# A change to a kernel

A Trainium2 kernel in raw Bass. Each change is traced through the code before it is run; then its result is given, and at the end why.

## The inputs

From the reference program:

~~~python
kernel_name = 'mk_cond_seq_d1_seqx_r4_5a38b0'
_drawn_inputs = setup_inputs
def setup_inputs(seed: int=0):
    np.random.seed(seed)
    _w = jnp.asarray
    def _rec_inputs():
        import jax
        import jax.numpy as jnp
        _rk = jax.random.key(seed)
        x = -0.0003929 + 0.9999 * jax.random.normal(jax.random.fold_in(_rk, 1), (16, 256, 256), jnp.float32)
        _lenS = 256 - jax.random.randint(jax.random.fold_in(_rk, 7), (16,), 0, max(1, 256 // 4) + 1, jnp.int32)
        _lenS2 = 256 - jax.random.randint(jax.random.fold_in(_rk, 8), (16,), 0, max(1, 256 // 4) + 1, jnp.int32)
        cond_256 = -0.0209273 + 1.04763 * jax.random.normal(jax.random.fold_in(_rk, 11), (16, 64), jnp.float32)
        return (x, cond_256)
    x, cond_256 = _rec_inputs()
    def _L0_cond_setup():
        import jax, jax.numpy as jnp
        import numpy as np
        EPS = 1e-06
        def act_quant(x):
            scale = 127.0 / jnp.clip(jnp.max(jnp.abs(x), axis=-1, keepdims=True), 1e-05, None)
            return jnp.clip(jnp.round(x * scale), -128.0, 127.0) / scale
        def weight_quant(w):
            scale = 1.0 / jnp.clip(jnp.mean(jnp.abs(w)), 1e-05, None)
            return jnp.clip(jnp.round(w * scale), -1.0, 1.0) / scale
        key = jax.random.key(seed)
        k0, k1, k2, k3, k4 = jax.random.split(key, 5)
        B, S, D, FF, C = (4, 1024, 256, 1024, 64)
        return {'x': jax.random.normal(k0, (B, S, D), jnp.float32), 'cond': jax.random.normal(k1, (B, C), jnp.float32), 'norm_w': jax.random.normal(k2, (D, C), jnp.float32) * 0.02, 'up_w': jax.random.normal(k3, (2 * FF, D), jnp.float32) * 0.02, 'down_w': jax.random.normal(k4, (D, FF), jnp.float32) * 0.02}
    _L0_cond_all = _L0_cond_setup()
    _L0_cond_in = {k: v for k, v in _L0_cond_all.items() if k in ('norm_w', 'up_w', 'down_w')}
    del _L0_cond_all
    return {'x': x, 'cond_256': cond_256, 'L0_cond_norm_w': _L0_cond_in['norm_w'], 'L0_cond_up_w': _L0_cond_in['up_w'], 'L0_cond_down_w': _L0_cond_in['down_w']}
def setup_inputs(seed=0):
    import zlib
    import numpy as np
    out = dict(_drawn_inputs(seed))
    spreads = {}
    factors = {'cond_256': 8.0, 'L0_cond_norm_w': 8.0}
    for name, (base, spread) in spreads.items():
        noise = np.random.default_rng([zlib.crc32(name.encode()), seed]).standard_normal(out[name].shape)
        drawn = base * np.exp(spread * noise) if base else spread * noise
        out[name] = jnp.asarray(drawn.astype(out[name].dtype))
    for name, factor in factors.items():
        out[name] = (out[name] * factor).astype(out[name].dtype)
    return out
~~~

## The kernel

This version passes the check below.

~~~python
from contextlib import ExitStack
import concourse.bass as bass
from concourse import mybir
P = 128
F32 = mybir.dt.float32
F32R = mybir.dt.float32r
FP16 = mybir.dt.float16
BF16 = mybir.dt.bfloat16
I32 = mybir.dt.int32
ALU = mybir.AluOpType
ACT = mybir.ActivationFunctionType
AX = mybir.AxisListType
EPS = 1e-6
CLIP = 1e-5
QMAX = 127.0
ROUND = 1.5 * 2.0 ** 23
FP16_BIAS = 1536.0
ROUND_FP16 = ROUND + 0x6600
RSQRT_SEED = float(0x5F3759DF)
RSQRT_STEPS = 4
def gated_ffn(nc, x_rows, x_cols, cond_t, norm_t, up_t, down_t, out_rows):
    bodies, _, K, body_tokens = x_cols.shape
    batches, _, per_batch, D = x_rows.shape
    C = cond_t.shape[0]
    UP_BLOCKS, BLOCK = up_t.shape[1], up_t.shape[3]
    HALVES = UP_BLOCKS // 2
    FF = HALVES * BLOCK
    FCH = FF // P
    TILES = body_tokens // P
    ROWS = TILES // per_batch
    TOK = per_batch * P
    assert K * P == D and FCH * P == FF and bodies * ROWS == batches
    with ExitStack() as ctx:
        def sb(name, shape, dt):
            return ctx.enter_context(nc.sbuf_tensor(name, shape, dt))
        def psum(name, shape, dt):
            return ctx.enter_context(nc.psum_tensor(name, shape, dt))
        def sem(name):
            return ctx.enter_context(nc.semaphore(name))
        x_sb = sb("x_sb", [P, batches, per_batch, D], F32)
        xt_sb = sb("xt_sb", [P, bodies, K, body_tokens], F32)
        up_sb = sb("up_sb", [P, UP_BLOCKS, K, BLOCK], F32)
        down_sb = sb("down_sb", [P, FCH, D], F32)
        cond_sb = sb("cond_sb", [C, batches], F32)
        norm_sb = sb("norm_sb", [C, K, P], F32)
        up_hi = sb("up_hi", [P, UP_BLOCKS, K, BLOCK], F32R)
        up_lo = sb("up_lo", [P, UP_BLOCKS, K, BLOCK], F32R)
        xs_hi = sb("xs_hi", [P, ROWS, K, TOK], F32R)
        xs_lo = sb("xs_lo", [P, ROWS, K, TOK], F32R)
        down_round = sb("down_round", [P, FCH, D], F32)
        down_abs = sb("down_abs", [P, FCH, D], F32)
        down_q = sb("down_q", [P, FCH, D], BF16)
        h_q = sb("h_q", [P, 2, FCH, P], BF16)
        gelu = sb("gelu", [P, HALVES, BLOCK], F32)
        h = sb("h", [P, 2, FF], F32)
        h_round = sb("h_round", [P, 2, FF], F32)
        ident = sb("ident", [P, P], FP16)
        ones = sb("ones", [P, P], F32)
        round_bias = sb("round_bias", [P, 1], F32)
        scale_sb = sb("scale_sb", [P, K, batches], F32)
        square = sb("square", [P, TILES, D], F32)
        sumsq = sb("sumsq", [P, TILES], F32)
        ms = sb("ms", [P, TILES], F32)
        rs = sb("rs", [P, TILES], F32)
        rs_next = sb("rs_next", [P, TILES], F32)
        newton = sb("newton", [P, TILES], F32)
        absmax = sb("absmax", [P, HALVES], F32)
        rowmax = sb("rowmax", [P, 1], F32)
        clipped = sb("clipped", [P, 1], F32)
        inverse = sb("inverse", [P, 1], F32)
        quant = sb("quant", [P, 2], F32)
        dequant = sb("dequant", [P, 2], F32)
        down_sum = sb("down_sum", [P, 1], F32)
        down_mean = sb("down_mean", [P, 1], F32)
        down_scale = sb("down_scale", [P, 1], F32)
        down_factor = sb("down_factor", [P, 1], F32)
        gate_ps = [psum(f"gate_ps{c}", [P, BLOCK], F32) for c in range(HALVES)]
        val_ps = [psum(f"val_ps{c}", [P, BLOCK], F32) for c in range(HALVES)]
        turn_ps = [psum(f"turn_ps{n}", [P, FF], FP16) for n in range(2)]
        y_ps = [psum(f"y_ps{n}", [P, 512], F32) for n in range(2)]
        cond_loaded = sem("cond_loaded")
        up_loaded = [sem(f"up_loaded{n}") for n in range(UP_BLOCKS)]
        down_loaded = sem("down_loaded")
        xt_loaded = sem("xt_loaded")
        x_loaded = sem("x_loaded")
        stored = sem("stored")
        ident_zero = sem("ident_zero")
        ident_ready = sem("ident_ready")
        ones_ready = sem("ones_ready")
        bias_ready = sem("bias_ready")
        scale_ps_ready = sem("scale_ps_ready")
        scale_ready = sem("scale_ready")
        up_hi_ready = sem("up_hi_ready")
        up_lo_ready = sem("up_lo_ready")
        down_sum_ready = sem("down_sum_ready")
        down_sum_ps_ready = sem("down_sum_ps_ready")
        down_step = sem("down_step")
        down_q_ready = sem("down_q_ready")
        sumsq_ready = sem("sumsq_ready")
        newton_step = sem("newton_step")
        ms_ready = sem("ms_ready")
        rs_next_ready = sem("rs_next_ready")
        rs_ready = sem("rs_ready")
        xs_hi_ready = sem("xs_hi_ready")
        xs_ready = sem("xs_ready")
        gate_ready = sem("gate_ready")
        val_ready = sem("val_ready")
        gelu_ready = sem("gelu_ready")
        h_ready = sem("h_ready")
        absmax_ready = sem("absmax_ready")
        rowmax_ready = sem("rowmax_ready")
        clipped_ready = sem("clipped_ready")
        inverse_ready = sem("inverse_ready")
        quant_ready = sem("quant_ready")
        dequant_ready = sem("dequant_ready")
        round_ready = sem("round_ready")
        turned = sem("turned")
        h_q_ready = sem("h_q_ready")
        y_ready = sem("y_ready")
        y_done = sem("y_done")
        block = ctx.enter_context(nc.Block())
        @block.sync
        def _(sp):
            sp.dma_start(cond_sb[:, :], cond_t).then_inc(cond_loaded, 16)
            sp.dma_start(norm_sb[:, :, :], norm_t).then_inc(cond_loaded, 16)
            sp.dma_start(xt_sb[:, 0, :, :], x_cols[0]).then_inc(xt_loaded, 16)
            for n in range(UP_BLOCKS):
                sp.dma_start(up_sb[:, n, :, :], up_t[:, n, :, :]).then_inc(up_loaded[n], 16)
                if n == 0:
                    sp.dma_start(x_sb[:, 0:ROWS, :, :], x_rows[0:ROWS].rearrange("b p j d -> p b j d"))\
                        .then_inc(x_loaded, 16)
            sp.dma_start(down_sb[:, :, :], down_t).then_inc(down_loaded, 16)
            with sp.Fori(1, bodies) as i:
                sp.wait_ge(xt_loaded, 16 * i)
                sp.dma_start(xt_sb[:, bass.ds(i, 1), :, :].rearrange("p o k t -> p (o k t)"),
                             x_cols[bass.ds(i, 1)].rearrange("o p k t -> p (o k t)"))\
                    .then_inc(xt_loaded, 16)
                sp.wait_ge(x_loaded, 16 * i)
                sp.dma_start(x_sb[:, bass.ds(i * ROWS, ROWS), :, :],
                             x_rows[bass.ds(i * ROWS, ROWS)].rearrange("b p j d -> p b j d"))\
                    .then_inc(x_loaded, 16)
            with sp.Fori(0, batches) as b:
                sp.wait_ge(y_done, (b + 1) * per_batch)
                sp.dma_start(out_rows[bass.ds(b, 1)].rearrange("o p j d -> (o p) (j d)"),
                             x_sb[:, bass.ds(b, 1), :, :].rearrange("p o j d -> p (o j d)")).then_inc(stored, 16)
            sp.wait_ge(stored, 16 * batches)
        @block.gpsimd
        def _(pool):
            nc.gpsimd.memset(ones[:, :], 1.0).then_inc(ones_ready, 1)
            nc.gpsimd.memset(round_bias[:, :], ROUND_FP16).then_inc(bias_ready, 1)
            nc.gpsimd.memset(ident[:, :], 0.0).then_inc(ident_zero, 1)
            pool.wait_ge(ident_zero, 1)
            nc.gpsimd.affine_select(out=ident[:, :], in_=ident[:, :], compare_op=ALU.not_equal, fill=1.0,
                                    base=0, pattern=[[-1, P]], channel_multiplier=1).then_inc(ident_ready, 1)
        @block.tensor
        def _(pe):
            def parts(b_slot, j):
                tokens = slice((j % per_batch) * P, (j % per_batch + 1) * P)
                for k in range(K):
                    yield k, xs_hi[:, b_slot, k, tokens], up_hi
                    yield k, xs_hi[:, b_slot, k, tokens], up_lo
                    yield k, xs_lo[:, b_slot, k, tokens], up_hi
            def up_product(out, j, n, done):
                every = list(parts(j // per_batch, j))
                for m, (k, x_part, up_part) in enumerate(every):
                    mm = nc.tensor.matmul(out[:, :], x_part, up_part[:, n, k, :],
                                          start=(m == 0), stop=(m == len(every) - 1))
                mm.then_inc(done, 1)
            def gate_half(i, j, c, first):
                t = i * TILES + j
                if first and j == 0:
                    pe.wait_ge(up_hi_ready, 2 * c + 1)
                    pe.wait_ge(up_lo_ready, 2 * c + 1)
                else:
                    pe.wait_ge(gelu_ready, HALVES * (t - 1) + c + 1)
                up_product(gate_ps[c], j, 2 * c, gate_ready)
            def val_half(i, j, c, first):
                t = i * TILES + j
                if first and j == 0:
                    pe.wait_ge(up_hi_ready, 2 * c + 2)
                    pe.wait_ge(up_lo_ready, 2 * c + 2)
                else:
                    pe.wait_ge(h_ready, HALVES * (t - 1) + c + 1)
                up_product(val_ps[c], j, 2 * c + 1, val_ready)
            def turn(t, slot, reused):
                pe.wait_ge(round_ready, t + 1)
                if reused:
                    pe.wait_ge(h_q_ready, t - 1)
                low = h_round[:, slot, :].bitcast(FP16).rearrange("p (f two) -> p f two", two=2)[:, :, 0]
                for n in range(FCH):
                    mm = nc.tensor.transpose(turn_ps[slot][:, n * P:(n + 1) * P],
                                             low[:, n * P:(n + 1) * P], ident[:, :])
                mm.then_inc(turned, 1)
            def down_product(t, slot, reused):
                pe.wait_ge(h_q_ready, t + 1)
                if reused:
                    pe.wait_ge(y_done, t - 1)
                for n in range(FCH):
                    mm = nc.tensor.matmul(y_ps[slot][:, 0:D], h_q[:, slot, n, :], down_q[:, n, :],
                                          start=(n == 0), stop=(n == FCH - 1))
                mm.then_inc(y_ready, 1)
            def body(i, first):
                for j in range(TILES):
                    t = i * TILES + j
                    if j % per_batch == 0:
                        pe.wait_ge(xs_ready, i * ROWS + j // per_batch + 1)
                    gate_half(i, j, 0, first)
                    val_half(i, j, 0, first)
                    gate_half(i, j, 1, first)
                    if not (first and j == 0):
                        turn(t - 1, (j - 1) % 2, not (first and j < 3))
                    val_half(i, j, 1, first)
                    if not (first and j == 0):
                        down_product(t - 1, (j - 1) % 2, not (first and j < 3))
            pe.wait_ge(cond_loaded, 32)
            for k in range(K):
                mm = nc.tensor.matmul(y_ps[1][:, k * batches:(k + 1) * batches], norm_sb[:, k, :], cond_sb[:, :],
                                      start=True, stop=True)
            mm.then_inc(scale_ps_ready, 1)
            pe.wait_ge(ones_ready, 1)
            pe.wait_ge(ident_ready, 1)
            pe.wait_ge(down_sum_ready, 1)
            nc.tensor.matmul(y_ps[0][:, 0:1], ones[:, :], down_sum[:, :], start=True, stop=True)\
                .then_inc(down_sum_ps_ready, 1)
            body(0, True)
            with pe.Fori(1, bodies) as i:
                body(i, False)
            last = bodies * TILES - 1
            turn(last, last % 2, True)
            down_product(last, last % 2, True)
        @block.scalar
        def _(act):
            def sum_of_squares(i, j):
                row = x_sb[:, bass.ds(i * ROWS + j // per_batch, 1), j % per_batch, :]\
                    .rearrange("p o d -> p (o d)")
                nc.scalar.activation(square[:, j, :], row, ACT.Square,
                                     accum_out=sumsq[:, j:j + 1]).then_inc(sumsq_ready, 1)
            def gelu_half(i, j, c, first):
                t = i * TILES + j
                act.wait_ge(gate_ready, HALVES * t + c + 1)
                if j == 0 and c == 0:
                    act.wait_ge(rs_ready, i + 1)
                if not (first and j == 0):
                    act.wait_ge(h_ready, HALVES * (t - 1) + c + 1)
                nc.scalar.activation(gelu[:, c, :], gate_ps[c][:, :], ACT.Gelu,
                                     scale=rs[:, j:j + 1]).then_inc(gelu_ready, 1)
            def round_rows(t, slot, reused):
                act.wait_ge(quant_ready, t + 1)
                if reused:
                    act.wait_ge(turned, t - 1)
                nc.scalar.activation(h_round[:, slot, :], h[:, slot, :], ACT.Identity,
                                     scale=quant[:, slot:slot + 1], bias=round_bias[:, :])\
                    .then_inc(round_ready, 1)
            def body(i, first, last):
                for j in range(TILES):
                    t = i * TILES + j
                    if j == 0 and not last:
                        act.wait_ge(x_loaded, 16 * (i + 2))
                        act.wait_ge(ms_ready, i + 1)
                    gelu_half(i, j, 0, first)
                    if not (first and j == 0):
                        round_rows(t - 1, (j - 1) % 2, not (first and j < 3))
                    if not last:
                        sum_of_squares(i + 1, j)
                    gelu_half(i, j, 1, first)
            act.wait_ge(x_loaded, 16)
            for j in range(TILES):
                sum_of_squares(0, j)
            for n in range(UP_BLOCKS):
                act.wait_ge(up_loaded[n], 16)
                nc.scalar.activation(up_hi[:, n, :, :], up_sb[:, n, :, :], ACT.Copy).then_inc(up_hi_ready, 1)
            act.wait_ge(down_loaded, 16)
            nc.scalar.activation(down_abs[:, :, :], down_sb[:, :, :], ACT.Abs, accum_out=down_sum[:, :])\
                .then_inc(down_sum_ready, 1)
            act.wait_ge(bias_ready, 1)
            body(0, True, False)
            with act.Fori(1, bodies - 1) as i:
                body(i, False, False)
            body(bodies - 1, False, True)
            last = bodies * TILES - 1
            round_rows(last, last % 2, True)
        @block.vector
        def _(dve):
            def rsqrt(i):
                v, y = ms[:, :], rs_next[:, :]
                steps = 3 * RSQRT_STEPS
                dve.wait_ge(sumsq_ready, (i + 1) * TILES)
                nc.vector.tensor_scalar(v, sumsq[:, :], 1.0 / D, EPS, ALU.mult, ALU.add)\
                    .then_inc(ms_ready, 1)
                dve.wait_ge(ms_ready, i + 1)
                nc.vector.tensor_scalar(y.bitcast(I32), v.bitcast(I32), -0.5, RSQRT_SEED, ALU.mult, ALU.add)\
                    .then_inc(newton_step, 1)
                for n in range(RSQRT_STEPS):
                    dve.wait_ge(newton_step, i * steps + 3 * n + 1)
                    nc.vector.scalar_tensor_tensor(newton[:, :], y, -0.5, y, ALU.mult, ALU.mult)\
                        .then_inc(newton_step, 1)
                    dve.wait_ge(newton_step, i * steps + 3 * n + 2)
                    nc.vector.tensor_tensor(newton[:, :], newton[:, :], v, ALU.mult).then_inc(newton_step, 1)
                    dve.wait_ge(newton_step, i * steps + 3 * n + 3)
                    ins = nc.vector.scalar_tensor_tensor(y, newton[:, :], 1.5, y, ALU.add, ALU.mult)
                    if n < RSQRT_STEPS - 1:
                        ins.then_inc(newton_step, 1)
                    else:
                        ins.then_inc(rs_next_ready, 1)
            def next_rsqrt(i, reused):
                if reused:
                    dve.wait_ge(quant_ready, i * TILES)
                dve.wait_ge(rs_next_ready, i + 1)
                nc.vector.tensor_copy(rs[:, :], rs_next[:, :]).then_inc(rs_ready, 1)
            def scaled_parts(i, row, reused):
                b = i * ROWS + row
                if row == 0:
                    dve.wait_ge(xt_loaded, 16 * (i + 1))
                if reused:
                    dve.wait_ge(val_ready, (b - ROWS + 1) * per_batch * HALVES)
                tokens = slice(row * TOK, (row + 1) * TOK)
                for k in range(K):
                    xt = xt_sb[:, bass.ds(i, 1), k, tokens].rearrange("p o t -> p (o t)")
                    nc.vector.tensor_scalar(xs_hi[:, row, k, :], xt, scale_sb[:, k, bass.ds(b, 1)], None, ALU.mult)\
                        .then_inc(xs_hi_ready, 1)
                for k in range(K):
                    xt = xt_sb[:, bass.ds(i, 1), k, tokens].rearrange("p o t -> p (o t)")
                    dve.wait_ge(xs_hi_ready, b * K + k + 1)
                    ins = nc.vector.scalar_tensor_tensor(xs_lo[:, row, k, :], xt, scale_sb[:, k, bass.ds(b, 1)],
                                                         xs_hi[:, row, k, :].bitcast(F32), ALU.mult, ALU.subtract)
                ins.then_inc(xs_ready, 1)
            def h_half(i, j, c, first):
                t = i * TILES + j
                slot = j % 2
                columns = slice(c * BLOCK, (c + 1) * BLOCK)
                dve.wait_ge(val_ready, HALVES * t + c + 1)
                dve.wait_ge(gelu_ready, HALVES * t + c + 1)
                if c == 0 and not (first and j < 2):
                    dve.wait_ge(round_ready, t - 1)
                nc.vector.tensor_tensor(h[:, slot, columns], val_ps[c][:, :], gelu[:, c, :], ALU.mult)\
                    .then_inc(h_ready, 1)
                dve.wait_ge(h_ready, HALVES * t + c + 1)
                nc.vector.tensor_reduce(absmax[:, c:c + 1], h[:, slot, columns], AX.X, ALU.max,
                                        apply_absolute_value=True).then_inc(absmax_ready, 1)
            def row_factors(i, j):
                t = i * TILES + j
                slot = j % 2
                r = rs[:, j:j + 1]
                dve.wait_ge(absmax_ready, HALVES * (t + 1))
                nc.vector.tensor_scalar(rowmax[:, :], absmax[:, 0:1], absmax[:, 1:2], r, ALU.max, ALU.mult)\
                    .then_inc(rowmax_ready, 1)
                dve.wait_ge(rowmax_ready, t + 1)
                nc.vector.tensor_scalar(clipped[:, :], rowmax[:, :], CLIP, None, ALU.max).then_inc(clipped_ready, 1)
                dve.wait_ge(clipped_ready, t + 1)
                nc.vector.reciprocal(inverse[:, :], clipped[:, :]).then_inc(inverse_ready, 1)
                dve.wait_ge(inverse_ready, t + 1)
                nc.vector.tensor_scalar(quant[:, slot:slot + 1], inverse[:, :], r, QMAX, ALU.mult, ALU.mult)\
                    .then_inc(quant_ready, 1)
                nc.vector.tensor_scalar(dequant[:, slot:slot + 1], clipped[:, :], down_factor[:, :], None,
                                        ALU.mult).then_inc(dequant_ready, 1)
            def integers(t, slot, reused):
                dve.wait_ge(turned, t + 1)
                if reused:
                    dve.wait_ge(y_ready, t - 1)
                nc.vector.tensor_scalar(h_q[:, slot, :, :].rearrange("p n t -> p (n t)"), turn_ps[slot][:, :],
                                        -FP16_BIAS, None, ALU.add).then_inc(h_q_ready, 1)
            def result(i, j):
                t = i * TILES + j
                row = x_sb[:, bass.ds(i * ROWS + j // per_batch, 1), j % per_batch, :]\
                    .rearrange("p o d -> p (o d)")
                dve.wait_ge(y_ready, t + 1)
                dve.wait_ge(dequant_ready, t + 1)
                nc.vector.scalar_tensor_tensor(row, y_ps[j % 2][:, 0:D], dequant[:, j % 2:j % 2 + 1], row,
                                               ALU.mult, ALU.add).then_inc(y_done, 1)
            def before(i, j):
                return (i, j - 1) if j else (i - 1, TILES - 1)
            def body(i, first, last):
                for j in range(TILES):
                    t = i * TILES + j
                    h_half(i, j, 0, first)
                    if j == 0:
                        scaled_parts(i, 1, not first)
                    if j == per_batch and not last:
                        scaled_parts(i + 1, 0, True)
                    if not (first and j == 0):
                        integers(t - 1, (j - 1) % 2, not (first and j < 3))
                    if first and j == 0:
                        down_weights()
                    if j == TILES - 1 and not last:
                        rsqrt(i + 1)
                    h_half(i, j, 1, first)
                    row_factors(i, j)
                    if j == TILES - 1 and not last:
                        next_rsqrt(i + 1, True)
                    if not (first and j == 0):
                        result(*before(i, j))
            def down_weights():
                dve.wait_ge(down_sum_ps_ready, 1)
                nc.vector.tensor_scalar(down_mean[:, :], y_ps[0][:, 0:1], 1.0 / (FF * D), CLIP, ALU.mult, ALU.max)\
                    .then_inc(down_step, 1)
                dve.wait_ge(down_step, 1)
                nc.vector.tensor_scalar(down_factor[:, :], down_mean[:, :], 1.0 / QMAX, None, ALU.mult)\
                    .then_inc(down_step, 1)
                nc.vector.reciprocal(down_scale[:, :], down_mean[:, :]).then_inc(down_step, 1)
                dve.wait_ge(down_step, 3)
                dve.wait_ge(down_sum_ready, 1)
                nc.vector.tensor_scalar(down_round[:, :, :], down_sb[:, :, :], down_scale[:, :], 1.0,
                                        ALU.mult, ALU.min).then_inc(down_step, 1)
                dve.wait_ge(down_step, 4)
                nc.vector.tensor_scalar(down_round[:, :, :], down_round[:, :, :], -1.0, ROUND,
                                        ALU.max, ALU.add).then_inc(down_step, 1)
                dve.wait_ge(down_step, 5)
                nc.vector.tensor_scalar(down_q[:, :, :], down_round[:, :, :], -ROUND, None, ALU.add)\
                    .then_inc(down_q_ready, 1)
            dve.wait_ge(scale_ps_ready, 1)
            nc.vector.tensor_scalar(scale_sb[:, :, :].rearrange("p k b -> p (k b)"), y_ps[1][:, 0:K * batches],
                                    1.0, None, ALU.add).then_inc(scale_ready, 1)
            dve.wait_ge(scale_ready, 1)
            scaled_parts(0, 0, False)
            for n in range(UP_BLOCKS):
                dve.wait_ge(up_hi_ready, n + 1)
                nc.vector.tensor_tensor(up_lo[:, n, :, :], up_sb[:, n, :, :], up_hi[:, n, :, :].bitcast(F32),
                                        ALU.subtract).then_inc(up_lo_ready, 1)
                if n == 0:
                    rsqrt(0)
                    next_rsqrt(0, False)
            body(0, True, False)
            with dve.Fori(1, bodies - 1) as i:
                body(i, False, False)
            body(bodies - 1, False, True)
            last = bodies * TILES - 1
            integers(last, last % 2, True)
            result(bodies - 1, TILES - 1)
def kernel(x, cond_256, L0_cond_norm_w, L0_cond_up_w, L0_cond_down_w):
    import numpy as np
    import concourse.bacc as bacc
    from concourse.bass_utils import run_bass_kernel_spmd
    x, cond, norm_w, up_w, down_w = (np.asarray(a) for a in (x, cond_256, L0_cond_norm_w, L0_cond_up_w,
                                                             L0_cond_down_w))
    batches, seq, d = x.shape
    ff = down_w.shape[1]
    per_batch, k, half, body_rows = seq // P, d // P, ff // 2, 2
    x_rows = x.reshape(batches, P, per_batch, d)
    x_cols = x_rows.reshape(batches // body_rows, body_rows, P, per_batch, k, P).transpose(0, 5, 4, 1, 3, 2)
    x_cols = x_cols.reshape(batches // body_rows, P, k, body_rows * seq)
    up_t = up_w.reshape(2, 2, half, k, P)[::-1].transpose(4, 1, 0, 3, 2).reshape(P, 4, k, half)
    down_t = down_w.reshape(d, ff // P, P).transpose(2, 1, 0)
    norm_t = norm_w.reshape(k, P, -1).transpose(2, 0, 1)
    arrays = {"x_rows": x_rows, "x_cols": x_cols, "cond_t": cond.T, "norm_t": norm_t, "up_t": up_t,
              "down_t": down_t}
    arrays = {name: np.ascontiguousarray(a) for name, a in arrays.items()}
    nc = bacc.Bacc("TRN2", target_bir_lowering=False, num_devices=1)
    args = [nc.dram_tensor(name, a.shape, mybir.dt.from_np(a.dtype), kind="ExternalInput").ap()
            for name, a in arrays.items()]
    out = nc.dram_tensor("y_rows", x_rows.shape, F32, kind="ExternalOutput").ap()
    gated_ffn(nc, *args, out)
    r = run_bass_kernel_spmd(nc, [arrays], core_ids=[0])
    return r.results[0]["y_rows"].reshape(batches, seq, d)
~~~

## The check

Each version is built for the chip and then run in the instruction-level simulator with its race detector on. The run must end, and the outputs must be finite and agree with the reference within bounds. A version can fail by a data race, a semaphore race, a deadlock, NaN or inf, wrong values, a read of memory that it has not written, or a refusal by the build. The simulator fills memory that was never written with NaN and refuses most reads of bytes that still belong to an earlier tile. The race detector takes semaphore waits and drains, with what follows from them, as order. Queue order serves between TensorE's matmuls and transposes, except in the row-tile case below; on another engine it does not order a compute instruction's write after an earlier compute instruction's read, whatever the distance. It also counts as data races, when nothing orders them, two engines on one PSUM bank and 32-partition quadrant, reads included; two matmuls from different row tiles of one tiling mode into one bank and quadrant; and two Pool instructions in which different Q7 cores both read or both write the same 16 partitions, the cores being counted from each operand's start partition. A wait on an engine's compute instruction covers its earlier compute instructions. Most reads of SBUF or PSUM bytes last written under another tensor's name are refused, padding included.

## Change 1, to the kernel above

~~~diff
--- before.py
+++ after.py
@@ -4,7 +4,6 @@
 P = 128
 F32 = mybir.dt.float32
 F32R = mybir.dt.float32r
-FP16 = mybir.dt.float16
 BF16 = mybir.dt.bfloat16
 I32 = mybir.dt.int32
 ALU = mybir.AluOpType
@@ -14,8 +13,6 @@
 CLIP = 1e-5
 QMAX = 127.0
 ROUND = 1.5 * 2.0 ** 23
-FP16_BIAS = 1536.0
-ROUND_FP16 = ROUND + 0x6600
 RSQRT_SEED = float(0x5F3759DF)
 RSQRT_STEPS = 4
 def gated_ffn(nc, x_rows, x_cols, cond_t, norm_t, up_t, down_t, out_rows):
@@ -52,21 +49,21 @@
         down_q = sb("down_q", [P, FCH, D], BF16)
         h_q = sb("h_q", [P, 2, FCH, P], BF16)
         gelu = sb("gelu", [P, HALVES, BLOCK], F32)
-        h = sb("h", [P, 2, FF], F32)
+        h = sb("h", [P, 2, FF + 1], F32)
         h_round = sb("h_round", [P, 2, FF], F32)
-        ident = sb("ident", [P, P], FP16)
+        h_int = sb("h_int", [P, 2, FF], BF16)
+        scale_sb = sb("scale_sb", [P, K, batches], F32)
         ones = sb("ones", [P, P], F32)
         round_bias = sb("round_bias", [P, 1], F32)
-        scale_sb = sb("scale_sb", [P, K, batches], F32)
         square = sb("square", [P, TILES, D], F32)
         sumsq = sb("sumsq", [P, TILES], F32)
         ms = sb("ms", [P, TILES], F32)
         rs = sb("rs", [P, TILES], F32)
+        rs_quant = sb("rs_quant", [P, TILES], F32)
         rs_next = sb("rs_next", [P, TILES], F32)
         newton = sb("newton", [P, TILES], F32)
-        absmax = sb("absmax", [P, HALVES], F32)
-        rowmax = sb("rowmax", [P, 1], F32)
-        clipped = sb("clipped", [P, 1], F32)
+        absmax = sb("absmax", [P, 1], F32)
+        rowmax = sb("rowmax", [P, 2], F32)
         inverse = sb("inverse", [P, 1], F32)
         quant = sb("quant", [P, 2], F32)
         dequant = sb("dequant", [P, 2], F32)
@@ -76,7 +73,7 @@
         down_factor = sb("down_factor", [P, 1], F32)
         gate_ps = [psum(f"gate_ps{c}", [P, BLOCK], F32) for c in range(HALVES)]
         val_ps = [psum(f"val_ps{c}", [P, BLOCK], F32) for c in range(HALVES)]
-        turn_ps = [psum(f"turn_ps{n}", [P, FF], FP16) for n in range(2)]
+        setup_ps = psum("setup_ps", [P, 512], F32)
         y_ps = [psum(f"y_ps{n}", [P, 512], F32) for n in range(2)]
         cond_loaded = sem("cond_loaded")
         up_loaded = [sem(f"up_loaded{n}") for n in range(UP_BLOCKS)]
@@ -84,8 +81,8 @@
         xt_loaded = sem("xt_loaded")
         x_loaded = sem("x_loaded")
         stored = sem("stored")
-        ident_zero = sem("ident_zero")
-        ident_ready = sem("ident_ready")
+        sp_passed = sem("sp_passed")
+        pool_passed = sem("pool_passed")
         ones_ready = sem("ones_ready")
         bias_ready = sem("bias_ready")
         scale_ps_ready = sem("scale_ps_ready")
@@ -99,7 +96,6 @@
         sumsq_ready = sem("sumsq_ready")
         newton_step = sem("newton_step")
         ms_ready = sem("ms_ready")
-        rs_next_ready = sem("rs_next_ready")
         rs_ready = sem("rs_ready")
         xs_hi_ready = sem("xs_hi_ready")
         xs_ready = sem("xs_ready")
@@ -109,49 +105,106 @@
         h_ready = sem("h_ready")
         absmax_ready = sem("absmax_ready")
         rowmax_ready = sem("rowmax_ready")
-        clipped_ready = sem("clipped_ready")
         inverse_ready = sem("inverse_ready")
         quant_ready = sem("quant_ready")
         dequant_ready = sem("dequant_ready")
         round_ready = sem("round_ready")
-        turned = sem("turned")
-        h_q_ready = sem("h_q_ready")
+        h_int_ready = sem("h_int_ready")
+        turned = [sem(f"turned{n}") for n in range(2)]
         y_ready = sem("y_ready")
         y_done = sem("y_done")
         block = ctx.enter_context(nc.Block())
+        def wait_alone(engine, semaphore, value, passed):
+            engine.wait_ge(semaphore, value)
+            engine.sem_inc(passed, 1)
+        def of_slot(i, j):
+            return i * (TILES // 2) + j // 2
+        def before(i, j):
+            return (i, j - 1) if j >= 1 else (i - 1, j - 1 + TILES)
+        def two_before(i, j):
+            return before(*before(i, j))
         @block.sync
         def _(sp):
-            sp.dma_start(cond_sb[:, :], cond_t).then_inc(cond_loaded, 16)
-            sp.dma_start(norm_sb[:, :, :], norm_t).then_inc(cond_loaded, 16)
-            sp.dma_start(xt_sb[:, 0, :, :], x_cols[0]).then_inc(xt_loaded, 16)
-            for n in range(UP_BLOCKS):
-                sp.dma_start(up_sb[:, n, :, :], up_t[:, n, :, :]).then_inc(up_loaded[n], 16)
-                if n == 0:
-                    sp.dma_start(x_sb[:, 0:ROWS, :, :], x_rows[0:ROWS].rearrange("b p j d -> p b j d"))\
-                        .then_inc(x_loaded, 16)
-            sp.dma_start(down_sb[:, :, :], down_t).then_inc(down_loaded, 16)
-            with sp.Fori(1, bodies) as i:
-                sp.wait_ge(xt_loaded, 16 * i)
+            def load_body(i, other_loads):
+                if other_loads:
+                    sp.wait_ge(xt_loaded, 16 * i)
+                    sp.wait_ge(x_loaded, 16 * i)
                 sp.dma_start(xt_sb[:, bass.ds(i, 1), :, :].rearrange("p o k t -> p (o k t)"),
                              x_cols[bass.ds(i, 1)].rearrange("o p k t -> p (o k t)"))\
                     .then_inc(xt_loaded, 16)
-                sp.wait_ge(x_loaded, 16 * i)
                 sp.dma_start(x_sb[:, bass.ds(i * ROWS, ROWS), :, :],
                              x_rows[bass.ds(i * ROWS, ROWS)].rearrange("b p j d -> p b j d"))\
                     .then_inc(x_loaded, 16)
-            with sp.Fori(0, batches) as b:
+            def store_row(b):
                 sp.wait_ge(y_done, (b + 1) * per_batch)
                 sp.dma_start(out_rows[bass.ds(b, 1)].rearrange("o p j d -> (o p) (j d)"),
                              x_sb[:, bass.ds(b, 1), :, :].rearrange("p o j d -> p (o j d)")).then_inc(stored, 16)
+            def turn(t, slot, reused):
+                if reused:
+                    wait_alone(sp, y_ready, t - 1, sp_passed)
+                wait_alone(sp, h_int_ready, t + 1, sp_passed)
+                sp.dma_start_transpose(h_q[:, slot, :, :], h_int[:, slot, :]).then_inc(turned[slot], 16)
+            def body(i, first, load):
+                if load:
+                    load_body(i + 2, True)
+                for j in range(TILES):
+                    turn(i * TILES + j, j % 2, not (first and j < 2))
+                    if j % per_batch == 1 and not (first and j == 1):
+                        store_row(i * ROWS + j // per_batch - 1)
+            sp.dma_start(cond_sb[:, :], cond_t).then_inc(cond_loaded, 16)
+            sp.dma_start(norm_sb[:, :, :], norm_t).then_inc(cond_loaded, 16)
+            sp.dma_start(up_sb[:, 0, :, :], up_t[:, 0, :, :]).then_inc(up_loaded[0], 16)
+            load_body(0, False)
+            for n in range(1, UP_BLOCKS):
+                sp.dma_start(up_sb[:, n, :, :], up_t[:, n, :, :]).then_inc(up_loaded[n], 16)
+            sp.dma_start(down_sb[:, :, :], down_t).then_inc(down_loaded, 16)
+            load_body(1, True)
+            body(0, True, True)
+            with sp.Fori(1, bodies - 2) as i:
+                body(i, False, True)
+            body(bodies - 2, False, False)
+            body(bodies - 1, False, False)
+            store_row(batches - 1)
             sp.wait_ge(stored, 16 * batches)
         @block.gpsimd
         def _(pool):
+            def rsqrt(i):
+                v, y = ms[:, :], rs_next[:, :]
+                steps = 1 + 4 * RSQRT_STEPS
+                pool_wait(sumsq_ready, (i + 1) * TILES)
+                nc.gpsimd.tensor_scalar(v, sumsq[:, :], 1.0 / D, EPS, ALU.mult, ALU.add).then_inc(ms_ready, 1)
+                pool_wait(ms_ready, i + 1)
+                nc.gpsimd.tensor_scalar(y.bitcast(I32), v.bitcast(I32), -0.5, RSQRT_SEED, ALU.mult, ALU.add)\
+                    .then_inc(newton_step, 1)
+                for n in range(RSQRT_STEPS):
+                    at = i * steps + 4 * n
+                    pool_wait(newton_step, at + 1)
+                    nc.gpsimd.tensor_tensor(newton[:, :], y, y, ALU.mult).then_inc(newton_step, 1)
+                    pool_wait(newton_step, at + 2)
+                    nc.gpsimd.tensor_tensor(newton[:, :], newton[:, :], v, ALU.mult).then_inc(newton_step, 1)
+                    pool_wait(newton_step, at + 3)
+                    nc.gpsimd.tensor_scalar(newton[:, :], newton[:, :], -0.5, 1.5, ALU.mult, ALU.add)\
+                        .then_inc(newton_step, 1)
+                    pool_wait(newton_step, at + 4)
+                    nc.gpsimd.tensor_tensor(y, newton[:, :], y, ALU.mult).then_inc(newton_step, 1)
+                pool_wait(newton_step, (i + 1) * steps)
+            def use_rs(tiles):
+                nc.gpsimd.tensor_scalar(rs_quant[:, tiles], rs_next[:, tiles], QMAX, None, ALU.mult)\
+                    .then_inc(rs_ready, 1)
+                nc.gpsimd.tensor_copy(rs[:, tiles], rs_next[:, tiles]).then_inc(rs_ready, 1)
+            def pool_wait(semaphore, value):
+                wait_alone(pool, semaphore, value, pool_passed)
             nc.gpsimd.memset(ones[:, :], 1.0).then_inc(ones_ready, 1)
-            nc.gpsimd.memset(round_bias[:, :], ROUND_FP16).then_inc(bias_ready, 1)
-            nc.gpsimd.memset(ident[:, :], 0.0).then_inc(ident_zero, 1)
-            pool.wait_ge(ident_zero, 1)
-            nc.gpsimd.affine_select(out=ident[:, :], in_=ident[:, :], compare_op=ALU.not_equal, fill=1.0,
-                                    base=0, pattern=[[-1, P]], channel_multiplier=1).then_inc(ident_ready, 1)
+            nc.gpsimd.memset(round_bias[:, :], ROUND).then_inc(bias_ready, 1)
+            rsqrt(0)
+            use_rs(slice(0, TILES - 1))
+            use_rs(slice(TILES - 1, TILES))
+            with pool.Fori(1, bodies) as i:
+                rsqrt(i)
+                pool_wait(quant_ready, i * TILES - 1)
+                use_rs(slice(0, TILES - 1))
+                pool_wait(quant_ready, i * TILES)
+                use_rs(slice(TILES - 1, TILES))
         @block.tensor
         def _(pe):
             def parts(b_slot, j):
@@ -182,17 +235,9 @@
                 else:
                     pe.wait_ge(h_ready, HALVES * (t - 1) + c + 1)
                 up_product(val_ps[c], j, 2 * c + 1, val_ready)
-            def turn(t, slot, reused):
-                pe.wait_ge(round_ready, t + 1)
-                if reused:
-                    pe.wait_ge(h_q_ready, t - 1)
-                low = h_round[:, slot, :].bitcast(FP16).rearrange("p (f two) -> p f two", two=2)[:, :, 0]
-                for n in range(FCH):
-                    mm = nc.tensor.transpose(turn_ps[slot][:, n * P:(n + 1) * P],
-                                             low[:, n * P:(n + 1) * P], ident[:, :])
-                mm.then_inc(turned, 1)
-            def down_product(t, slot, reused):
-                pe.wait_ge(h_q_ready, t + 1)
+            def down_product(i, j, reused):
+                t, slot = i * TILES + j, j % 2
+                pe.wait_ge(turned[slot], 16 * (of_slot(i, j) + 1))
                 if reused:
                     pe.wait_ge(y_done, t - 1)
                 for n in range(FCH):
@@ -206,28 +251,27 @@
                         pe.wait_ge(xs_ready, i * ROWS + j // per_batch + 1)
                     gate_half(i, j, 0, first)
                     val_half(i, j, 0, first)
+                    if first and j == 1:
+                        pe.wait_ge(ones_ready, 1)
+                        pe.wait_ge(down_sum_ready, 1)
+                        nc.tensor.matmul(setup_ps[:, 0:1], ones[:, :], down_sum[:, :], start=True, stop=True)\
+                            .then_inc(down_sum_ps_ready, 1)
+                    if not (first and j < 2):
+                        if first and j == 2:
+                            pe.wait_ge(down_q_ready, 1)
+                        down_product(*two_before(i, j), not (first and j < 4))
                     gate_half(i, j, 1, first)
-                    if not (first and j == 0):
-                        turn(t - 1, (j - 1) % 2, not (first and j < 3))
                     val_half(i, j, 1, first)
-                    if not (first and j == 0):
-                        down_product(t - 1, (j - 1) % 2, not (first and j < 3))
             pe.wait_ge(cond_loaded, 32)
             for k in range(K):
-                mm = nc.tensor.matmul(y_ps[1][:, k * batches:(k + 1) * batches], norm_sb[:, k, :], cond_sb[:, :],
+                mm = nc.tensor.matmul(setup_ps[:, k * batches:(k + 1) * batches], norm_sb[:, k, :], cond_sb[:, :],
                                       start=True, stop=True)
             mm.then_inc(scale_ps_ready, 1)
-            pe.wait_ge(ones_ready, 1)
-            pe.wait_ge(ident_ready, 1)
-            pe.wait_ge(down_sum_ready, 1)
-            nc.tensor.matmul(y_ps[0][:, 0:1], ones[:, :], down_sum[:, :], start=True, stop=True)\
-                .then_inc(down_sum_ps_ready, 1)
             body(0, True)
             with pe.Fori(1, bodies) as i:
                 body(i, False)
-            last = bodies * TILES - 1
-            turn(last, last % 2, True)
-            down_product(last, last % 2, True)
+            down_product(bodies - 1, TILES - 2, True)
+            down_product(bodies - 1, TILES - 1, True)
         @block.scalar
         def _(act):
             def sum_of_squares(i, j):
@@ -238,8 +282,8 @@
             def gelu_half(i, j, c, first):
                 t = i * TILES + j
                 act.wait_ge(gate_ready, HALVES * t + c + 1)
-                if j == 0 and c == 0:
-                    act.wait_ge(rs_ready, i + 1)
+                if c == 0 and j in (0, TILES - 1):
+                    act.wait_ge(rs_ready, 4 * i + (2 if j == 0 else 4))
                 if not (first and j == 0):
                     act.wait_ge(h_ready, HALVES * (t - 1) + c + 1)
                 nc.scalar.activation(gelu[:, c, :], gate_ps[c][:, :], ACT.Gelu,
@@ -247,8 +291,8 @@
             def round_rows(t, slot, reused):
                 act.wait_ge(quant_ready, t + 1)
                 if reused:
-                    act.wait_ge(turned, t - 1)
-                nc.scalar.activation(h_round[:, slot, :], h[:, slot, :], ACT.Identity,
+                    act.wait_ge(h_int_ready, t - 1)
+                nc.scalar.activation(h_round[:, slot, :], h[:, slot, 0:FF], ACT.Identity,
                                      scale=quant[:, slot:slot + 1], bias=round_bias[:, :])\
                     .then_inc(round_ready, 1)
             def body(i, first, last):
@@ -260,8 +304,9 @@
                     gelu_half(i, j, 0, first)
                     if not (first and j == 0):
                         round_rows(t - 1, (j - 1) % 2, not (first and j < 3))
-                    if not last:
-                        sum_of_squares(i + 1, j)
+                    if j < TILES // 2 and not last:
+                        sum_of_squares(i + 1, 2 * j)
+                        sum_of_squares(i + 1, 2 * j + 1)
                     gelu_half(i, j, 1, first)
             act.wait_ge(x_loaded, 16)
             for j in range(TILES):
@@ -281,32 +326,6 @@
             round_rows(last, last % 2, True)
         @block.vector
         def _(dve):
-            def rsqrt(i):
-                v, y = ms[:, :], rs_next[:, :]
-                steps = 3 * RSQRT_STEPS
-                dve.wait_ge(sumsq_ready, (i + 1) * TILES)
-                nc.vector.tensor_scalar(v, sumsq[:, :], 1.0 / D, EPS, ALU.mult, ALU.add)\
-                    .then_inc(ms_ready, 1)
-                dve.wait_ge(ms_ready, i + 1)
-                nc.vector.tensor_scalar(y.bitcast(I32), v.bitcast(I32), -0.5, RSQRT_SEED, ALU.mult, ALU.add)\
-                    .then_inc(newton_step, 1)
-                for n in range(RSQRT_STEPS):
-                    dve.wait_ge(newton_step, i * steps + 3 * n + 1)
-                    nc.vector.scalar_tensor_tensor(newton[:, :], y, -0.5, y, ALU.mult, ALU.mult)\
-                        .then_inc(newton_step, 1)
-                    dve.wait_ge(newton_step, i * steps + 3 * n + 2)
-                    nc.vector.tensor_tensor(newton[:, :], newton[:, :], v, ALU.mult).then_inc(newton_step, 1)
-                    dve.wait_ge(newton_step, i * steps + 3 * n + 3)
-                    ins = nc.vector.scalar_tensor_tensor(y, newton[:, :], 1.5, y, ALU.add, ALU.mult)
-                    if n < RSQRT_STEPS - 1:
-                        ins.then_inc(newton_step, 1)
-                    else:
-                        ins.then_inc(rs_next_ready, 1)
-            def next_rsqrt(i, reused):
-                if reused:
-                    dve.wait_ge(quant_ready, i * TILES)
-                dve.wait_ge(rs_next_ready, i + 1)
-                nc.vector.tensor_copy(rs[:, :], rs_next[:, :]).then_inc(rs_ready, 1)
             def scaled_parts(i, row, reused):
                 b = i * ROWS + row
                 if row == 0:
@@ -335,30 +354,36 @@
                 nc.vector.tensor_tensor(h[:, slot, columns], val_ps[c][:, :], gelu[:, c, :], ALU.mult)\
                     .then_inc(h_ready, 1)
                 dve.wait_ge(h_ready, HALVES * t + c + 1)
-                nc.vector.tensor_reduce(absmax[:, c:c + 1], h[:, slot, columns], AX.X, ALU.max,
-                                        apply_absolute_value=True).then_inc(absmax_ready, 1)
+                if c == 0:
+                    nc.vector.tensor_reduce(h[:, slot, FF:FF + 1], h[:, slot, columns], AX.X, ALU.max,
+                                            apply_absolute_value=True).then_inc(absmax_ready, 1)
+                else:
+                    dve.wait_ge(absmax_ready, HALVES * t + 1)
+                    nc.vector.tensor_reduce(absmax[:, :], h[:, slot, BLOCK:FF + 1], AX.X, ALU.max,
+                                            apply_absolute_value=True).then_inc(absmax_ready, 1)
             def row_factors(i, j):
                 t = i * TILES + j
                 slot = j % 2
-                r = rs[:, j:j + 1]
                 dve.wait_ge(absmax_ready, HALVES * (t + 1))
-                nc.vector.tensor_scalar(rowmax[:, :], absmax[:, 0:1], absmax[:, 1:2], r, ALU.max, ALU.mult)\
+                nc.vector.tensor_scalar(rowmax[:, slot:slot + 1], absmax[:, :], rs[:, j:j + 1], CLIP, ALU.mult, ALU.max)\
                     .then_inc(rowmax_ready, 1)
+                if j in (0, TILES - 1):
+                    dve.wait_ge(rs_ready, 4 * i + (2 if j == 0 else 4))
                 dve.wait_ge(rowmax_ready, t + 1)
-                nc.vector.tensor_scalar(clipped[:, :], rowmax[:, :], CLIP, None, ALU.max).then_inc(clipped_ready, 1)
-                dve.wait_ge(clipped_ready, t + 1)
-                nc.vector.reciprocal(inverse[:, :], clipped[:, :]).then_inc(inverse_ready, 1)
+                nc.vector.reciprocal(inverse[:, :], rowmax[:, slot:slot + 1]).then_inc(inverse_ready, 1)
                 dve.wait_ge(inverse_ready, t + 1)
-                nc.vector.tensor_scalar(quant[:, slot:slot + 1], inverse[:, :], r, QMAX, ALU.mult, ALU.mult)\
+                nc.vector.tensor_tensor(quant[:, slot:slot + 1], rs_quant[:, j:j + 1], inverse[:, :], ALU.mult)\
                     .then_inc(quant_ready, 1)
-                nc.vector.tensor_scalar(dequant[:, slot:slot + 1], clipped[:, :], down_factor[:, :], None,
-                                        ALU.mult).then_inc(dequant_ready, 1)
-            def integers(t, slot, reused):
-                dve.wait_ge(turned, t + 1)
+            def row_results(t, slot):
+                nc.vector.tensor_scalar(dequant[:, slot:slot + 1], rowmax[:, slot:slot + 1], down_factor[:, :],
+                                        None, ALU.mult).then_inc(dequant_ready, 1)
+            def integers(i, j, reused):
+                t, slot = i * TILES + j, j % 2
+                dve.wait_ge(round_ready, t + 1)
                 if reused:
-                    dve.wait_ge(y_ready, t - 1)
-                nc.vector.tensor_scalar(h_q[:, slot, :, :].rearrange("p n t -> p (n t)"), turn_ps[slot][:, :],
-                                        -FP16_BIAS, None, ALU.add).then_inc(h_q_ready, 1)
+                    dve.wait_ge(turned[slot], 16 * of_slot(i, j))
+                nc.vector.tensor_scalar(h_int[:, slot, :], h_round[:, slot, :], -ROUND, None, ALU.add)\
+                    .then_inc(h_int_ready, 1)
             def result(i, j):
                 t = i * TILES + j
                 row = x_sb[:, bass.ds(i * ROWS + j // per_batch, 1), j % per_batch, :]\
@@ -367,31 +392,26 @@
                 dve.wait_ge(dequant_ready, t + 1)
                 nc.vector.scalar_tensor_tensor(row, y_ps[j % 2][:, 0:D], dequant[:, j % 2:j % 2 + 1], row,
                                                ALU.mult, ALU.add).then_inc(y_done, 1)
-            def before(i, j):
-                return (i, j - 1) if j else (i - 1, TILES - 1)
             def body(i, first, last):
                 for j in range(TILES):
                     t = i * TILES + j
                     h_half(i, j, 0, first)
+                    if not (first and j == 0):
+                        integers(*before(i, j), not (first and j < 3))
+                        if first and j == 1:
+                            down_weights()
+                        row_results(t - 1, (j - 1) % 2)
+                    if not (first and j < 2):
+                        result(*two_before(i, j))
                     if j == 0:
                         scaled_parts(i, 1, not first)
                     if j == per_batch and not last:
                         scaled_parts(i + 1, 0, True)
-                    if not (first and j == 0):
-                        integers(t - 1, (j - 1) % 2, not (first and j < 3))
-                    if first and j == 0:
-                        down_weights()
-                    if j == TILES - 1 and not last:
-                        rsqrt(i + 1)
                     h_half(i, j, 1, first)
                     row_factors(i, j)
-                    if j == TILES - 1 and not last:
-                        next_rsqrt(i + 1, True)
-                    if not (first and j == 0):
-                        result(*before(i, j))
             def down_weights():
                 dve.wait_ge(down_sum_ps_ready, 1)
-                nc.vector.tensor_scalar(down_mean[:, :], y_ps[0][:, 0:1], 1.0 / (FF * D), CLIP, ALU.mult, ALU.max)\
+                nc.vector.tensor_scalar(down_mean[:, :], setup_ps[:, 0:1], 1.0 / (FF * D), CLIP, ALU.mult, ALU.max)\
                     .then_inc(down_step, 1)
                 dve.wait_ge(down_step, 1)
                 nc.vector.tensor_scalar(down_factor[:, :], down_mean[:, :], 1.0 / QMAX, None, ALU.mult)\
@@ -408,7 +428,7 @@
                 nc.vector.tensor_scalar(down_q[:, :, :], down_round[:, :, :], -ROUND, None, ALU.add)\
                     .then_inc(down_q_ready, 1)
             dve.wait_ge(scale_ps_ready, 1)
-            nc.vector.tensor_scalar(scale_sb[:, :, :].rearrange("p k b -> p (k b)"), y_ps[1][:, 0:K * batches],
+            nc.vector.tensor_scalar(scale_sb[:, :, :].rearrange("p k b -> p (k b)"), setup_ps[:, 0:K * batches],
                                     1.0, None, ALU.add).then_inc(scale_ready, 1)
             dve.wait_ge(scale_ready, 1)
             scaled_parts(0, 0, False)
@@ -416,15 +436,14 @@
                 dve.wait_ge(up_hi_ready, n + 1)
                 nc.vector.tensor_tensor(up_lo[:, n, :, :], up_sb[:, n, :, :], up_hi[:, n, :, :].bitcast(F32),
                                         ALU.subtract).then_inc(up_lo_ready, 1)
-                if n == 0:
-                    rsqrt(0)
-                    next_rsqrt(0, False)
             body(0, True, False)
             with dve.Fori(1, bodies - 1) as i:
                 body(i, False, False)
             body(bodies - 1, False, True)
             last = bodies * TILES - 1
-            integers(last, last % 2, True)
+            integers(bodies - 1, TILES - 1, True)
+            row_results(last, last % 2)
+            result(bodies - 1, TILES - 2)
             result(bodies - 1, TILES - 1)
 def kernel(x, cond_256, L0_cond_norm_w, L0_cond_up_w, L0_cond_down_w):
     import numpy as np
~~~

### Trace

1. Hunks in order.
- Constants: FP16 names go, and `round_bias` now holds `ROUND`.
- Buffers: `h` grows to FF+1 columns. `h_int` (BF16) and `rs_quant` are new. `absmax` becomes [P,1] and `rowmax` [P,2]. `ident` and `clipped` go.
- PSUM: two `turn_ps` banks become one `setup_ps`.
- Semaphores: `turned` becomes a pair, `h_int_ready` and two `*_passed` are new, `h_q_ready` goes.
- Sync: loads, transposes and stores share one stream.
- Pool: takes over rsqrt.
- PE: `turn` goes, and `down_product` runs two tiles late.
- ACT: new `rs_ready` counts, and squares in pairs.
- DVE: new absmax, factor, integer and result code.

2. Sizes. bodies=8, TILES=4, ROWS=2, per_batch=2, K=2, HALVES=2, BLOCK=512, FF=1024, FCH=8, so t runs 0..31. PSUM holds gate 2 + val 2 + setup 1 + y 2 = 7 banks. SBUF grows by about 4 KiB on roughly 180 KiB, below the usable 208.

3. Transpose legality. `sp.dma_start_transpose(h_q[:, slot, :, :], h_int[:, slot, :])` is issued from SP, on 2-byte data, with 128 partitions and an SBUF destination. The Trainium skill's DMA page asks for exactly these, and warns only of two transposing streams. SP is the only one here, and plain loads beside it need nothing. The layout wanted is h_q[p,n,t] = h_int[t, n*128+p], which is what the removed PE transposes gave. How the builder shapes a [128,8,128] destination is not printed; it matches the full transpose split by 128-row blocks.

4. Do in-flight transposes share a semaphore? `turned[slot]` for tile t is raised only after SP waits `y_ready, t - 1`, the product of t-2, which itself waited `16 * (of_slot + 1)`. With t=2: slot 0, y_ready 1, and turned[0] already at 16. So one is in flight per semaphore. of_slot = 2i + j//2 = t//2, giving PE waits of 16, 32, ... 256. That y_ready wait also covers overwriting h_q.

5. h_int. `integers` writes slot t%2 after `round_ready, t+1`, and, when reused, after `turned[slot], 16*(t//2)`: for t=2 that is 16, so the transpose of tile 0 has finished reading. The flag `not (first and j < 3)` is given for t-1, and j=3 is t-1=2, the first reuse. `h_round` is rewritten after `h_int_ready, t - 1`, meaning integers(t-2) is done.

6. Load counts. SP runs load 0 without a wait, load 1 waiting 16 on both, body 0 loads 2 waiting 32, and the loop i=1..5 loads 3..7. Bodies 6 and 7 load nothing. All eight are covered, one at a time per semaphore. ACT in body i wants `x_loaded, 16*(i+2)`, body i+1, issued at SP body i-1 or earlier.

7. Can SP block the pipeline? `store_row` after turn(t') with t' odd waits y_done t'-1, i.e. results through t'-2. result(t'-2) is issued by DVE at tile t' and needs down_product(t'-2), whose transpose precedes on SP. With t'=3: turn(3) waits h_int_ready 4, produced at DVE tile 4, by which time result(1) from tile 3 is done. turn(t) waits y_ready t-1, produced by PE at tile t. No cycle there.

8. PE against DVE. PE at tile t: gate0, val0, down_product(t-2), gate1, val1. DVE at tile t: h_half 0, integers(t-1), result(t-2), h_half 1. The transpose of t-2 comes from integers(t-2) at DVE tile t-1, before result(t-2) is awaited. integers(t-1) needs ACT's round_rows(t-1), issued after gelu_half(t,0), which needs only gate0 and h_ready of t-1. At tile 1, `down_weights` waits the setup matmul that PE issues after val0 of tile 1; PE needs only ACT's `down_sum_ready`, raised before ACT's body. At tile 2 PE waits `down_q_ready`, finished by DVE in tile 1. The tail, products 30 and 31, follows integers(30) at tile 31 and integers(31) after it. It drains.

9. setup_ps. The scale matmuls write it, DVE reads it and waits `scale_ready` before `scaled_parts`. PE's second write follows its wait on `xs_ready`, later on DVE, so that read is finished. y_ps reuse: from t=2 PE waits y_done t-1, the result of t-2. The unreused cases are tiles 0 and 1 at j=2,3.

10. Pool rsqrt counts. steps=17: the seed raises 1, and each of four rounds raises 4, so n=1 waits 5 and the last wait is 17(i+1). Each dependent pair has a wait, as the Trainium skill's GPSIMD page demands between Pool instructions. Does the new seed overwrite rs_next while use_rs still reads it? `pool_wait(ms_ready, i + 1)` waits on a later Pool instruction, which covers the earlier reads. newton is `y*y*v*-0.5+1.5`, then times y: the same iteration. Operands are SBUF only, and the I32 view is computed in fp32 as before.

11. rs. use_rs raises 4 per body: 4i+2 after tiles 0..2, 4i+4 after tile 3. ACT waits these at j=0 and j=3. In `row_factors` the read of `rs[:, j:j+1]` stands before `dve.wait_ge(rs_ready, ...)`: is it early? DVE already waited `gelu_ready` for this tile, and that gelu ran after ACT's wait on the same count, so the read is ordered. Overwriting: Pool waits quant_ready 4i-1, tile 4i-2 finished with columns 0..2 of rs and rs_quant, then 4i for column 3. dequant no longer reads rs.

12. absmax. The c=0 reduce writes `h[:, slot, FF:FF+1]`; c=1 waits `absmax_ready, 2t+1` and reduces BLOCK..FF, 513 elements including that column. round_rows takes 0:FF only. rowmax = max(absmax*rs, CLIP), quant = rs*127/rowmax: equal to the former value apart from rounding. h_int holds integers within ±127, exact in BF16.

13. Slots of rowmax and dequant. row_results(t-1) at tile t follows down_factor (tile 1, after the `down_step` waits inside down_weights). It rewrites the dequant slot that result(t-3) read at tile t-1; between them DVE waits `h_ready` of h_half(t-1,1), which covers that read. rowmax's slot is next written at tile t+1, after further such waits. result(t-2) waits dequant_ready t-1, met by row_results(t-2).

14. sumsq. ACT writes body i+1's four columns at j=0 and 1, after `ms_ready, i+1`, so Pool has read the old ones. result's write to x_sb follows ACT's square through sumsq, rs and gelu. The passed semaphores have no waiters.

15. Weighing. No cycle, stale slot or miscount was found. The riskiest new access is the transpose DMA into h_q over the earlier product's read, closed by `wait_alone(sp, y_ready, t - 1, sp_passed)`. The residual doubt is builder acceptance of the transpose and the Pool forms. The forecast is a pass.

Verdict before the run: it passes the check (chance of passing: 80 in 100).

### Result

The version passed the check.

## Why change 1 passed

A near version read memory that it had not written, or went out of bounds:

~~~text
RuntimeError: Attempt to read data for sbuf tensor down_factor (id: 42) accessed memory that's uninitialized
~~~

From that version to this one (the hunks that bear on the fault; 7 others are left out):

~~~diff
--- before.py
+++ after.py
@@ -64,5 +64,5 @@
         newton = sb("newton", [P, TILES], F32)
         absmax = sb("absmax", [P, 1], F32)
-        rowmax = sb("rowmax", [P, 1], F32)
+        rowmax = sb("rowmax", [P, 2], F32)
         inverse = sb("inverse", [P, 1], F32)
         quant = sb("quant", [P, 2], F32)
@@ -356,19 +366,21 @@
                 slot = j % 2
                 dve.wait_ge(absmax_ready, HALVES * (t + 1))
-                nc.vector.tensor_scalar(rowmax[:, :], absmax[:, :], rs[:, j:j + 1], CLIP, ALU.mult, ALU.max)\
+                nc.vector.tensor_scalar(rowmax[:, slot:slot + 1], absmax[:, :], rs[:, j:j + 1], CLIP, ALU.mult, ALU.max)\
                     .then_inc(rowmax_ready, 1)
                 if j in (0, TILES - 1):
                     dve.wait_ge(rs_ready, 4 * i + (2 if j == 0 else 4))
                 dve.wait_ge(rowmax_ready, t + 1)
-                nc.vector.reciprocal(inverse[:, :], rowmax[:, :]).then_inc(inverse_ready, 1)
+                nc.vector.reciprocal(inverse[:, :], rowmax[:, slot:slot + 1]).then_inc(inverse_ready, 1)
                 dve.wait_ge(inverse_ready, t + 1)
                 nc.vector.tensor_tensor(quant[:, slot:slot + 1], rs_quant[:, j:j + 1], inverse[:, :], ALU.mult)\
                     .then_inc(quant_ready, 1)
-                nc.vector.tensor_scalar(dequant[:, slot:slot + 1], rowmax[:, :], down_factor[:, :], None,
-                                        ALU.mult).then_inc(dequant_ready, 1)
-            def integers(t, slot, reused):
+            def row_results(t, slot):
+                nc.vector.tensor_scalar(dequant[:, slot:slot + 1], rowmax[:, slot:slot + 1], down_factor[:, :],
+                                        None, ALU.mult).then_inc(dequant_ready, 1)
+            def integers(i, j, reused):
+                t, slot = i * TILES + j, j % 2
                 dve.wait_ge(round_ready, t + 1)
                 if reused:
-                    dve.wait_ge(turned, 16 * (t - 1))
+                    dve.wait_ge(turned[slot], 16 * of_slot(i, j))
                 nc.vector.tensor_scalar(h_int[:, slot, :], h_round[:, slot, :], -ROUND, None, ALU.add)\
                     .then_inc(h_int_ready, 1)
@@ -386,7 +398,10 @@
                     h_half(i, j, 0, first)
                     if not (first and j == 0):
-                        integers(t - 1, (j - 1) % 2, not (first and j < 3))
+                        integers(*before(i, j), not (first and j < 3))
+                        if first and j == 1:
+                            down_weights()
+                        row_results(t - 1, (j - 1) % 2)
                     if not (first and j < 2):
-                        result(*((i, j - 2) if j >= 2 else (i - 1, j + 2)))
+                        result(*two_before(i, j))
                     if j == 0:
                         scaled_parts(i, 1, not first)
@@ -394,6 +409,4 @@
                         scaled_parts(i + 1, 0, True)
                     h_half(i, j, 1, first)
-                    if first and j == 1:
-                        down_weights()
                     row_factors(i, j)
             def down_weights():
@@ -429,5 +442,6 @@
             body(bodies - 1, False, True)
             last = bodies * TILES - 1
-            integers(last, last % 2, True)
+            integers(bodies - 1, TILES - 1, True)
+            row_results(last, last % 2)
             result(bodies - 1, TILES - 2)
             result(bodies - 1, TILES - 1)
~~~

The likeliest place to break is `dequant`, which reads `down_factor[:, :]`. The new kernel runs `down_weights()` on the vector queue only in tile 1 of the first body, because PE now issues the `down_sum` matmul at `if first and j == 1`.

In the near version the `dequant` instruction stood inside `row_factors`. That function runs at tile 0, while `down_weights()` came after `h_half(i, j, 1, first)` of tile 1. Tile 0 therefore read `down_factor` before anything wrote it, which is the tensor the message names. The reader is that `dequant` instruction, the only one in the printed code that reads `down_factor`.

Here `row_results(t - 1, (j - 1) % 2)` runs one tile late, directly after `down_weights()` at j=1. Inside `down_weights`, `dve.wait_ge(down_step, 3)` covers the `down_factor` write. Delaying the read carries tile t-1's row maximum into tile t, where `row_results` reads it before `row_factors` of tile t writes its own. `rowmax` now has two slots, although the `h_ready` wait in `h_half(i, j, 1, first)` between that read and that write would order them in one slot too. The tail adds `row_results(last, last % 2)`, so `result` of tile 31 gets its 32nd `dequant_ready`.

In the passing kernel before the change, `down_weights()` at `first and j == 0` preceded `row_factors`. The deciding rule, that unwritten memory may as a rule not be read, is from the check and the message.

The trace in hindsight. The forecast was right. Step 13 decided it: "row_results(t-1) at tile t follows down_factor" names the order that the near version lacked, and it also closes the slot reuse of `rowmax` and `dequant`. Step 15 ranked the transpose into `h_q` as riskiest instead, which is a judgement and not a false count.

Step 11 is false in "dequant no longer reads rs": the earlier code computed it from `clipped[:, :]` and `down_factor[:, :]`, so it did not read `rs` directly before either. The conclusion there is unaffected.

Step 8 is false in "which needs only gate0 and h_ready of t-1": at j=0 and j=3 `gelu_half` also waits `rs_ready`, and at j=0 ACT first waits `x_loaded` and `ms_ready`. PE's setup matmul likewise waits `ones_ready` besides `down_sum_ready`. These waits rest on loads and earlier work, so no cycle follows.

Step 10 overstates the GPSIMD page, which demands a wait where a Pool instruction reads partitions that a different Q7 core wrote; the waits here are still in place.

Step 3 is false in "exactly these" and "warns only of two transposing streams": the DMA page also asks for 32-byte SBUF alignment and no accumulate, and it warns of remote writes beside a transpose, of which this one-core kernel has none. The step also rested on a guess about how the builder shapes the [128,8,128] destination. The result settles that the build takes the transpose and the Pool forms, and that their simulated values agree; a chip run is not run.

To carry over. When a change moves a one-time setup step to a later tile of an unrolled first body, check every reader of its outputs in the earlier tiles; if a reader is delayed to fit, check that its other inputs have enough slots and that the tail issues the last one.
